# A change to a kernel

A Trainium2 kernel in raw Bass. Each change is traced through the code before it is run; then its result is given, and at the end why.

## The inputs

From the reference program:

~~~python
kernel_name = 'mk_vit_tower_postln_d4_tok_img256_r4_822c09'
~~~

The reference program's inputs, by name, type and shape:

~~~text
x: float32 [16, 3, 96, 96]
L0_tok_W: float32 [64, 768]
L0_tok_b: float32 [64]
L0_attn_ln_w: float32 [64]
L0_attn_ln_b: float32 [64]
L0_attn_Wu: float32 [64, 128]
L0_attn_bu: float32 [128]
L0_attn_Wv: float32 [64, 128]
L0_attn_bv: float32 [128]
L0_attn_Wbase: float32 [64, 128]
L0_attn_bbase: float32 [128]
L0_attn_q_w: float32 [1, 128]
L0_attn_q_b: float32 [1, 128]
L0_attn_k_w: float32 [1, 128]
L0_attn_k_b: float32 [1, 128]
L0_attn_w_rel: float32 [2047]
L0_attn_Wo: float32 [128, 64]
L0_attn_bo: float32 [64]
L0_ffn_gate_w: float32 [64, 8]
L0_ffn_gate_b: float32 [8]
L0_ffn_w1: float32 [8, 64, 256]
L0_ffn_b1: float32 [8, 256]
L0_ffn_w2: float32 [8, 256, 64]
L0_ffn_b2: float32 [8, 64]
L1_attn_nu_log: float32 [64]
L1_attn_theta_log: float32 [64]
L1_attn_gamma_log: float32 [64]
L1_attn_B_re: float32 [64, 64]
L1_attn_B_im: float32 [64, 64]
L1_attn_C_re: float32 [64, 64]
L1_attn_C_im: float32 [64, 64]
L1_ffn_router_w: float32 [8, 64]
L1_ffn_w1: float32 [8, 64, 64]
L1_ffn_b1: float32 [8, 64]
L1_ffn_w2: float32 [8, 64, 64]
L1_ffn_b2: float32 [8, 64]
L2_attn_Wq: float32 [64, 64]
L2_attn_Wk: float32 [64, 64]
L2_attn_Wv: float32 [64, 64]
L2_attn_Wo: float32 [64, 64]
L2_ffn_gamma: float32 [64]
L2_ffn_beta: float32 [64]
L2_ffn_Wr: float32 [64, 8]
L2_ffn_br: float32 [8]
L2_ffn_W1: float32 [8, 64, 128]
L2_ffn_b1: float32 [8, 128]
L2_ffn_W2: float32 [8, 128, 64]
L2_ffn_b2: float32 [8, 64]
L3_attn_W: float32 [64, 64]
L3_ffn_W1: float32 [64, 256]
L3_ffn_b1: float32 [256]
L3_ffn_Wg: float32 [256, 8]
L3_ffn_bg: float32 [8]
L3_ffn_Wd: float32 [8, 256, 64]
L3_ffn_bd: float32 [8, 64]
~~~

## The kernel

This version passes the check below. Parts that the changes do not touch are left out, as marked.

~~~python
from contextlib import ExitStack
import numpy as np
import concourse.bass as bass
from concourse import mybir
ALU = mybir.AluOpType
ACT = mybir.ActivationFunctionType
AX = mybir.AxisListType.X
F32 = mybir.dt.float32
BF16 = mybir.dt.bfloat16
I32 = mybir.dt.int32
P = 128
IMAGES, SIDE, PATCH, CHANNELS = 16, 96, 16, 3
POS = (SIDE // PATCH) ** 2
TOK = IMAGES * POS
D = 64
HALF = TOK // 2
TT, NT = 96, HALF // 96
PER = IMAGES // 2
IN_K = CHANNELS * PATCH * PATCH // P
E = 8
CAP = -(-5 * TOK // (4 * E))
MPE = 1024
HEADS, DH, TOP = 4, 16, 8
SPAD = 40
QT = 5
FT = 5
NEG = -1.0e30
EPS = 1e-5
FMAX = 3.4028234e38
PI = float(np.pi)
WIDTHS = [
# ... lines 32 to 45 left out
OFF = {}
_at = 0
for _name, _w in WIDTHS:
    OFF[_name] = (_at, _at + _w)
    _at += _w
WCOLS = _at
GROUPS = {"tok": ("tok_w", "gamma_log"), "a0": ("bu", "bo_row"), "f0": ("gate_w", "w1_0"), "f0b": ("w2_0", "w2_0"),
          "cen": ("lru_c1", "b2_2"), "r1": ("lru_b1", "w1_1"), "r2": ("wq2", "w1_2"), "r3": ("W3", "Wd")}
CONST_WIDTHS = [("ident", P), ("ident2", P), ("centre", P), ("mean", 2), ("rope_c", POS), ("rope_s", POS), ("sign", 1),
                ("first", E)]
COFF = {}
# ... lines 57 to 60 left out
CCOLS = _at
BCONST_WIDTHS = [("ones_tri", 2 * TT), ("ident", P), ("id2", D), ("selk", QT * P)]
BOFF = {}
# ... lines 64 to 66 left out
    _at += _w
BCOLS = _at
SEL1, SEL2 = 2 * E * P, E * P
SEMS = """tok_w const bconst sels maskk patch0 patch1 patch2 patch3 patch4 patch5
w_a0 w_f0 w_f0b w_cen w_r1 w_r2 w_r3
rows_c wo_c cen_c filled idrep
acc sq xc var ve rs bc hp xn
dve_step act_step pool_step
lru_exp lru_ang lru_sin lru_tab
proj_base proj_base_sw proj_v proj_u silu_base silu_v silu_u rope_in q_ready k_ready qk_done kern_ready ctx_done uc_ready
logits exp_in exp_out onehot counted comb_split comb_turned comb_t ctf_ready gates z_done act_out gated y_done
guard_read guarded
lru_u lru_w
# ... lines 80 to 84 left out
def tower(nc, patches, weights, consts, bconsts, sels, maskk, scratch, out):
    with ExitStack() as ctx:
        def sb(name, shape, dt=F32):
            return ctx.enter_context(nc.sbuf_tensor(name, shape, dt))
        S = {n: ctx.enter_context(nc.semaphore(n)) for n in SEMS}
        X = sb("patch_sb", [P, IN_K, TOK])
        WT = sb("weights_sb", [P, WCOLS])
        CT = sb("consts_sb", [P, CCOLS])
        BT = sb("bconsts_sb", [P, BCOLS], BF16)
        SL = sb("selectors", [6 * E, SEL1 + SEL2], BF16)
        def w(name, rows=P, r0=0):
            a, b = OFF[name]
            return WT[r0:r0 + rows, a:b]
        def c(name, rows=P, r0=0):
            a, b = COFF[name]
            return CT[r0:r0 + rows, a:b]
        def cb(name, rows=P, r0=0):
            a, b = BOFF[name]
            return BT[r0:r0 + rows, a:b]
        HP = sb("h", [P, HALF])
        XN = sb("xn", [P, HALF])
        XC = sb("centred", [P, HALF])
        SQ = sb("squares", [P, HALF])
        VE = sb("var_eps", [TT, 4 * NT])
        RS = sb("rstd", [TT, 4 * NT])
        mhalf = sb("minus_half", [P, 4 * NT])
        ones = sb("ones", [1, HALF])
        csum = sb("row_sums", [P, 32])
        U, B1, B2 = (sb(n, [P, TOK]) for n in ("u_sb", "base_sb", "base_sw_sb"))
        V = sb("v_sb", [P, 8, P])
        QP, QS, KP, KS = (sb(n, [P, TOK]) for n in ("qp", "qs", "kp", "ks"))
        QF, KF = sb("q_rot", [P, TOK]), sb("k_rot", [P, TOK])
        ST, KT = sb("s_biased", [P, 8, POS]), sb("kernel_T", [P, 8, POS])
        UC = sb("u_ctx", [P, TOK])
# ... lines 119 to 121 left out
        m6 = [sb(f"gate_col{i}", [P, 2 * NT]) for i in range(6)]
# ... lines 123 to 126 left out
        CTF = sb("combine_parts_T32", [6 * E, HALF])
        RING, GRING = 8, 4
        HR = sb("hidden", [P, RING, 2, HALF])
        HG = sb("hidden_gated", [P, GRING, 2, HALF])
        RY = sb("guard_y", [P, HALF])
# ... lines 132 to 141 left out
        WC, WS = sb("lru_wc", [P, TOK]), sb("lru_ws", [P, TOK])
        QA = sb("q_parts12", [P, QT * P], BF16)
        QB = sb("q_part3_sel", [P, QT * P], BF16)
        q2b = sb("q2_tmp", [D, QT * P], BF16)
        qres = sb("q_rest", [P, QT * P])
        KB = sb("k_parts_img", [P, POS * D], BF16)
        k1f = sb("k_rest", [TT, NT * P])
        kp3 = sb("k_parts_tok", [TT, 3, NT * P], BF16)
        SC = sb("scores", [P, QT, HEADS, SPAD])
        REP = sb("scores_rest", [P, QT, HEADS, SPAD])
        PR = sb("probs", [P, QT, HEADS, 64])
        top = sb("top8", [P, QT, HEADS, 8])
        d20 = [sb(f"row_stat{i}", [P, QT * HEADS]) for i in range(2)]
        PT = sb("probs_T", [P, 2, QT * P])
        VB = sb("v_blockdiag", [P, 2, IMAGES, 2 * DH])
        CX = sb("ctx2_sb", [P, HALF])
        XT = sb("x3_T", [P, HALF])
# ... lines 159 to 161 left out
        ET = sb("probs3_T", [POS, 8, P])
        HB = sb("h_by_image", [POS, PER, P])
        HH = HR[:, 0:2, :, :].rearrange("p c h n -> p c (h n)")
        G3 = sb("gates3_T", [E, FT, P])
        YM = X[:, :, :].rearrange("p k t -> p (k t)")[:, 0:FT * E * D].rearrange("p (i e d) -> p i e d", e=E, d=D)
        YR = sb("y3_sum", [P, FT, D])
        R = sb("residual", [P, FT, D])
        stat = sb("ln_stat_sb", [P, FT, 6])
        mv = sb("ln_mean_var", [P, FT, 2])
        O = sb("out_sb", [P, FT, D])
        warm = sb("table_warm", [1, 1])
        PS = ctx.enter_context(nc.psum_tensor("ps", [P, 8, 512], F32))
        ZA, ZB, G, YB, MB = 0, 2, 4, 6, 7
        def two(bank, rows=P, r0=0):
            return PS[r0:r0 + rows, bank:bank + 2, 0:HALF]
        def flat2(bank, n, rows=P):
            return PS[0:rows, bank:bank + 2, :].rearrange("p b f -> p (b f)")[:, 0:n]
        def halves(ap):
            return ap.rearrange("p (h n) -> p h n", h=2)
        psY = PS[:, YB, 0:HALF]
        psVar = PS[0:TT, G, 0:2 * NT]
# ... lines 183 to 187 left out
        def cols(t):
            return slice(t * TT, (t + 1) * TT)
        def rows(h):
            return slice(h * 64, h * 64 + 64)
        def img(b):
            return (b % 2) * 64, b // 2
        FFN = {0: (2 * E, lambda ch: ch // 2), 1: (E // 2, lambda ch: ch), 2: (E, lambda ch: ch)}
        BASE = {0: 0, 1: 2 * E, 2: 2 * E + E // 2}
        GBASE = {0: 0, 1: E, 2: E + E // 2}
        CHUNKS = 2 * E + E // 2 + E
        block = ctx.enter_context(nc.Block())
        @block.sync
        def _(sp):
            def load(group, sem):
                a, b = OFF[GROUPS[group][0]][0], OFF[GROUPS[group][1]][1]
                sp.dma_start(WT[:, a:b], weights[:, a:b]).then_inc(S[sem], 16)
            load("tok", "tok_w")
            for k in range(IN_K):
                sp.dma_start(X[:, k, :], patches[k]).then_inc(S[f"patch{k}"], 16)
            sp.dma_start(CT[:, :], consts).then_inc(S["const"], 16)
            load("a0", "w_a0")
            load("f0", "w_f0")
            sp.dma_start(BT[:, :], bconsts).then_inc(S["bconst"], 16)
            sp.dma_start(SL[:, :], sels).then_inc(S["sels"], 16)
            load("f0b", "w_f0b")
            for g in ("cen", "r1"):
                load(g, "w_" + g)
            sp.dma_start(KB[112:120, :], maskk).then_inc(S["maskk"], 16)
            for g in ("r2", "r3"):
                load(g, "w_" + g)
            for part in range(3):
                sp.wait_ge(S["k_parts"], part + 1)
                sp.dma_start(scratch[part].rearrange("(g p) e -> p g e", p=TT),
                             kp3[:, part, :].rearrange("p (g e) -> p g e", e=D)).then_inc(S["k_bounce"], 16)
            sp.wait_ge(S["k_bounce"], 3 * 16)
            sp.dma_start(KB[64:64 + 3 * IMAGES, :],
                         scratch.rearrange("a (b n) e -> (a b) (n e)", b=IMAGES)).then_inc(S["k_bcast"], 16)
            sp.wait_ge(S["hp"], 8 + FT)
            for i in range(4):
                at = (i // 2) * HALF + (i % 2) * P
                sp.dma_start(out[at:at + P, :], O[:, i, :]).then_inc(S["stored"], 16)
            for h in range(2):
                sp.dma_start(out[h * HALF + 2 * P:(h + 1) * HALF, :], O[32 * h:32 * h + 32, 4, :]).then_inc(S["stored"], 16)
            sp.wait_ge(S["stored"], 6 * 16)
        @block.gpsimd
        def _(pool):
            steps = [0]
            def link(ins):
                steps[0] += 1
                ins.then_inc(S["pool_step"], 1)
                pool.wait_ge(S["pool_step"], steps[0])
            def rstd(k):
                pool.wait_ge(S["ve"], k + 1)
                n = 4 * NT if k == 5 else 2 * NT
                pool.tensor_tensor(RS[:, 0:n], VE[:, 0:n], mhalf[0:TT, 0:n], ALU.pow).then_inc(S["rs"], 1)
            def gates32(n):
                pool.wait_ge(S["comb_t"], n + 1)
                pool.tensor_copy(CTF[:, :], CT3[:, :]).then_inc(S["ctf_ready"], 1)
            link(pool.memset(mhalf[:, :], -0.5))
            fills = [(ones[:, :], 1.0), (SC[:, :, :, :], NEG), (PR[:, :, :, SPAD:64], 0.0), (VB[:, :, :, :], 0.0),
                     (warm[:, :], 0.0), (rr[:, :], 1.0),
                     (mv[:, :, :], 1.0)]
            for n, (t, value) in enumerate(fills):
                pool.memset(t, value).then_inc(S["filled"], 1)
            pool.wait_ge(S["filled"], len(fills))
            pool.wait_ge(S["lru_exp"], 2)
            link(pool.tensor_scalar(par[:, 4:5], par[:, 2:3], 1.0 / (2 * PI), None, ALU.mult))
# ... lines 255 to 257 left out
            link(pool.tensor_scalar(par[:, 4:5], par[:, 7:8], -hi, par[:, 2:3], ALU.mult, ALU.add))
            link(pool.tensor_scalar(par[:, 4:5], par[:, 7:8], -(2 * PI - hi), par[:, 4:5], ALU.mult, ALU.add))
            pool.tensor_scalar(par[:, 4:5], par[:, 4:5], 3.1415925, -3.1415925, ALU.min, ALU.max)\
                .then_inc(S["lru_ang"], 1)
            link(pool.memset(ck[:, 0:1], 1.0))
            link(pool.memset(sk[:, 0:1], 0.0))
            link(pool.memset(rr[:, 0:TOK:POS], 0.0))
            rstd(0)
            pool.wait_ge(S["bconst"], 16)
            pool.tensor_copy(KB[0:64, :].rearrange("p (s e) -> p s e", s=POS),
                             cb("id2", 64).unsqueeze(1).to_broadcast([64, POS, D])).then_inc(S["idrep"], 1)
            pool.wait_ge(S["idrep"], 1)
            pool.tensor_copy(QB[64:120, :], cb("selk", 56, 64)).then_inc(S["idrep"], 1)
            pool.wait_ge(S["idrep"], 2)
            rstd(1)
            gates32(0)
            pool.wait_ge(S["lru_sin"], 2)
            link(pool.tensor_scalar(rr[:, :], rr[:, :], par[:, 1:2], None, ALU.mult))
            link(pool.tensor_copy(sk[:, 1:2], par[:, 5:6]))
            link(pool.tensor_scalar(tt1[:, 0:1], par[:, 6:7], par[:, 6:7], -2.0, ALU.mult, ALU.mult))
            link(pool.tensor_scalar(ck[:, 1:2], tt1[:, 0:1], 1.0, None, ALU.add))
            known = 1
            while known < POS - 1:
# ... lines 281 to 288 left out
                link(pool.tensor_tensor(ck[:, new], ck[:, new], tt1[:, 0:n], ALU.subtract))
                link(pool.tensor_tensor(sk[:, new], sk[:, new], tt2[:, 0:n], ALU.add))
                known += n
            pool.tensor_scalar(Cin[:, :], ck[:, :], par[:, 3:4], None, ALU.mult).then_inc(S["lru_tab"], 1)
            pool.tensor_scalar(Sin[:, :], sk[:, :], par[:, 3:4], c("sign"), ALU.mult, ALU.mult).then_inc(S["lru_tab"], 1)
            pool.tensor_scalar(Cout[:, :], ck[:, :], c("sign"), None, ALU.mult).then_inc(S["lru_tab"], 1)
            pool.tensor_scalar(Sout[:, :], sk[:, :], -1.0, None, ALU.mult).then_inc(S["lru_tab"], 1)
            rstd(2)
            rstd(3)
            gates32(1)
            rstd(4)
            rstd(5)
            gates32(2)
            rstd(6)
            rstd(7)
            pool.wait_ge(S["ve"], 9)
            pool.tensor_tensor(m6[5][:, 0:FT], m6[4][:, 0:FT], mhalf[:, 0:FT], ALU.pow).then_inc(S["rs"], 1)
        @block.tensor
        def _(pe):
            mm = pe.matmul
            def variance(k):
                pe.wait_ge(S["sq"], k + 1)
                for t in range(NT):
                    last = mm(psVar[:, 2 * t:2 * t + 2], SQ[:, cols(t)], c("mean"), start=True, stop=True)
                last.then_inc(S["var"], 1)
            def broadcast(dst, at):
                for t in range(NT):
                    for h in range(2):
                        last = mm(dst[rows(h), cols(t)], RS[:, at + 2 * t + h:at + 2 * t + h + 1].to_broadcast([TT, D]),
                                  c("ident", TT)[:, 0:TT], start=True, stop=True)
                last.then_inc(S["bc"], 1)
            def spread(k):
                pe.wait_ge(S["rs"], k + 1)
                broadcast(psBC, 0)
            def residual(name, stop=False):
                mm(psY, c(name), HP[:, :], start=True, stop=stop, skip_group_check=True)
            def logits(n, src, weight):
                for t in range(NT):
                    last = mm(PS[0:TT, MB, 2 * E * t:2 * E * (t + 1)], src[:, cols(t)], w(weight), start=True, stop=True)
                last.then_inc(S["logits"], 1)
            def ffn(n, src):
# ... lines 330 to 333 left out
                def up(ch):
                    z = ZA if ch % 2 == 0 else ZB
                    if ch >= 2:
                        pe.wait_ge(S["act_out"], BASE[n] + ch - 1)
                    for h in range(2):
                        last = mm(PS[:, z + h, 0:HALF], w1[rows(h), ch, :], src[rows(h), :], start=True, stop=True)
                    last.then_inc(S["z_done"], 1)
                def gate(g, before):
                    for h in range(2):
                        if before > 0:
                            pe.wait_ge(S["gated"], 2 * (BASE[n] + before - 1) + h + 1)
                        mm(PS[:, G + h, 0:HALF], sel[:, g, h, :], CT3[:, :], start=True, stop=True)\
                            .then_inc(S["gates"], 1)
                def down(ch):
                    pe.wait_ge(S["gated"], 2 * (BASE[n] + ch) + 2)
                    for h in range(2):
                        last = mm(PS[rows(h), YB, 0:HALF], w2[:, ch, :], HG[:, ch % GRING, h, :],
                                  start=False, stop=(ch == chunks - 1), skip_group_check=True)
                    last.then_inc(S["y_done"], 1)
                up(0)
                up(1)
# ... lines 355 to 381 left out
                    if ch > 0:
                        down(ch - 1)
                    if ch + 2 < chunks:
                        up(ch + 2)
                down(chunks - 1)
            pe.wait_ge(S["rows_c"], 2)
            pe.wait_ge(S["filled"], 1)
            mm(psY, w("tok_b_row", 1), ones[0:1, :], start=True, stop=False, skip_group_check=True)
            tokw = w("tok_w").rearrange("p (k d) -> p k d", k=IN_K)
            for k in range(IN_K):
                pe.wait_ge(S[f"patch{k}"], 16)
                for h in range(2):
                    last = mm(PS[rows(h), YB, 0:HALF], tokw[:, k, :], X[:, k, h * HALF:(h + 1) * HALF],
                              start=False, stop=(k == IN_K - 1), skip_group_check=True)
            last.then_inc(S["acc"], 1)
            for j in range(2):
                mm(PS[:, ZB + j, :].rearrange("p (a e) -> p a e", a=4), ones[0:1, 0:P],
# ... lines 399 to 402 left out
            pe.wait_ge(S["w_a0"], 16)
            pe.wait_ge(S["xn"], 1)
            for bank, name, sem in ((ZA, "Wbase", "proj_base"), (G, "Wbase_sw", "proj_base_sw")):
                for h in range(2):
# ... lines 407 to 434 left out
            pe.wait_ge(S["wo_c"], 1)
            pe.wait_ge(S["hp"], 1)
            residual("ident")
            mm(psY, w("bo_row", 1), ones[0:1, :], start=False, stop=False, skip_group_check=True)
            pe.wait_ge(S["uc_ready"], 1)
            for h in range(2):
                last = mm(PS[rows(h), YB, 0:HALF], w("Wo"), UC[:, h * HALF:(h + 1) * HALF],
                          start=False, stop=True, skip_group_check=True)
            last.then_inc(S["acc"], 1)
            variance(1)
            pe.wait_ge(S["xc"], 2)
            pe.wait_ge(S["w_f0"], 16)
            logits(0, XC, "gate_w")
            spread(1)
            pe.wait_ge(S["w_f0b"], 16)
            pe.wait_ge(S["hp"], 2)
            ffn(0, HP)
            pe.wait_ge(S["guard_read"], 1)
            residual("ident")
            pe.wait_ge(S["guarded"], 1)
            mm(psY, c("centre"), RY[:, :], start=False, stop=True, skip_group_check=True).then_inc(S["acc"], 1)
            variance(2)
            spread(2)
            pe.wait_ge(S["w_r1"], 16)
            pe.wait_ge(S["hp"], 3)
            for bank, name in ((ZA, "lru_b1"), (ZB, "lru_b2")):
                for h in range(2):
                    last = mm(PS[:, bank + h, 0:HALF], w(name)[rows(h), :], HP[rows(h), :], start=True, stop=True)
                last.then_inc(S["lru_u"], 1)
            pe.wait_ge(S["cen_c"], 1)
            residual("ident")
            for which, (name, src) in enumerate((("lru_c1", WC), ("lru_c2", WS))):
                pe.wait_ge(S["lru_w"], which + 1)
                for h in range(2):
                    last = mm(PS[rows(h), YB, 0:HALF], w(name), src[:, h * HALF:(h + 1) * HALF],
                              start=False, stop=(which == 1), skip_group_check=True)
            last.then_inc(S["acc"], 1)
            variance(3)
            pe.wait_ge(S["xc"], 4)
            logits(1, XC, "router_w")
            spread(3)
            pe.wait_ge(S["hp"], 4)
            ffn(1, HP)
            variance(4)
            spread(4)
            pe.wait_ge(S["w_r2"], 16)
            pe.wait_ge(S["hp"], 5)
            for t in range(NT):
                last = mm(PS[0:TT, ZA, t * P:(t + 1) * P], HP[:, cols(t)], w("wk"), start=True, stop=True)
# ... lines 484 to 529 left out
            pe.wait_ge(S["ctx2_ready"], 1)
            mm(psY, w("wo2"), CX[:, :], start=False, stop=True, skip_group_check=True).then_inc(S["acc"], 1)
            variance(5)
            pe.wait_ge(S["rs"], 6)
            broadcast(psBC2, 2 * NT)
            spread(5)
            pe.wait_ge(S["xn"], 2)
            logits(2, XN, "Wr")
            pe.wait_ge(S["hp"], 6)
            ffn(2, XN)
            variance(6)
            spread(6)
            pe.wait_ge(S["w_r3"], 16)
            pe.wait_ge(S["hp"], 7)
            mm(PS[:, ZB, 0:HALF], w("W3"), HP[:, :], start=True, stop=True).then_inc(S["x3_done"], 1)
            for b8 in range(PER):
# ... lines 546 to 564 left out
            for b8 in range(PER):
                r0 = (b8 % 2) * 64
                for h in range(2):
                    last = mm(PS[rows(h), YB, b8 * POS:(b8 + 1) * POS], HB[:, b8, rows(h)],
                              ET[:, 4 * h + b8 // 2, r0:r0 + POS], start=False, stop=True, skip_group_check=True)
            last.then_inc(S["acc"], 1)
            variance(7)
            spread(7)
            pe.wait_ge(S["hp"], 8)
            w13 = w("w1_3").rearrange("p (c f) -> p c f", c=2)
            for ch in range(2):
# ... lines 576 to 579 left out
            def tok3(i, ch):
                return HH[:, ch, i * P:min(TOK, (i + 1) * P)]
            def n3(i):
                return P if i < 4 else 64
# ... lines 584 to 613 left out
        def _(act):
            steps = [0]
            def link(ins):
                steps[0] += 1
                ins.then_inc(S["act_step"], 1)
                act.wait_ge(S["act_step"], steps[0])
            def square(k, sem, count):
                act.wait_ge(S[sem], count)
                act.activation(SQ[:, :], psY, ACT.Square).then_inc(S["sq"], 1)
            def table(func):
                act.activation(warm[:, :], warm[:, :], func)
            def hidden(n, func, chunk):
                for ch in chunk:
                    at = BASE[n] + ch
                    act.wait_ge(S["z_done"], at + 1)
                    if at >= RING:
                        act.wait_ge(S["gated"], 2 * (at - RING) + 2)
                    act.activation(HR[:, at % RING, :, :], two(ZA if ch % 2 == 0 else ZB), func,
                                   bias=w(f"b1_{n}")[:, ch:ch + 1]).then_inc(S["act_out"], 1)
            act.wait_ge(S["tok_w"], 16)
            link(act.activation(par[:, 0:1], w("nu"), ACT.Exp))
            link(act.activation(par[:, 1:2], par[:, 0:1], ACT.Exp, scale=-1.0))
            act.activation(par[:, 2:3], w("theta"), ACT.Exp).then_inc(S["lru_exp"], 1)
            act.activation(par[:, 3:4], w("gamma_log"), ACT.Exp).then_inc(S["lru_exp"], 1)
            act.wait_ge(S["lru_ang"], 1)
            act.activation(par[:, 5:6], par[:, 4:5], ACT.Sin).then_inc(S["lru_sin"], 1)
            act.activation(par[:, 6:7], par[:, 4:5], ACT.Sin, scale=0.5).then_inc(S["lru_sin"], 1)
            act.wait_ge(S["filled"], 6)
            table(ACT.Silu)
            square(0, "acc", 1)
            act.wait_ge(S["w_a0"], 16)
            act.wait_ge(S["proj_base"], 1)
            act.activation(halves(B1[:, :]), two(ZA), ACT.Silu, bias=w("bbase")).then_inc(S["silu_base"], 1)
            act.wait_ge(S["proj_base_sw"], 1)
            act.activation(halves(B2[:, :]), two(G), ACT.Silu, bias=w("bbase_sw")).then_inc(S["silu_base"], 1)
            act.wait_ge(S["silu_base"], 2)
            for dst, src, nm_ in ((QP, B1, "q_%s"), (QS, B2, "q_%s_sw"), (KP, B1, "k_%s"), (KS, B2, "k_%s_sw")):
                act.activation(dst[:, :], src[:, :], ACT.Identity, bias=w(nm_ % "b"), scale=w(nm_ % "w"))\
                   .then_inc(S["rope_in"], 1)
            act.wait_ge(S["proj_v"], 1)
            act.activation(V[:, :, :].rearrange("p q e -> p (q e)"), flat2(ZB, 8 * P), ACT.Silu)\
               .then_inc(S["silu_v"], 1)
            act.wait_ge(S["proj_u"], 1)
            act.activation(halves(U[:, :]), two(YB), ACT.Silu, bias=w("bu")).then_inc(S["silu_u"], 1)
            table(ACT.Exp)
            square(1, "acc", 2)
            act.wait_ge(S["exp_in"], 1)
            act.activation(ex[0:TT, :, :], t8[0][0:TT, :, :], ACT.Exp).then_inc(S["exp_out"], 1)
            act.wait_ge(S["w_f0"], 16)
            hidden(0, ACT.Relu, range(2 * E))
            table(ACT.Gelu)
            square(2, "acc", 3)
            square(3, "acc", 4)
            act.wait_ge(S["w_r1"], 16)
            hidden(1, ACT.Gelu, range(1))
            act.wait_ge(S["exp_in"], 2)
            act.activation(m6[2][0:TT, :], m6[1][0:TT, :], ACT.Tanh, scale=0.5).then_inc(S["exp_out"], 1)
            hidden(1, ACT.Gelu, range(1, E // 2))
            table(ACT.Exp)
            square(4, "y_done", BASE[2])
            act.wait_ge(S["v2_done"], 1)
            for hp in range(2):
                for h in range(2):
                    act.activation(VB[hp * 64:hp * 64 + POS, :, h * PER:(h + 1) * PER, hp * DH:(hp + 1) * DH],
                                   PS[hp * 64:hp * 64 + POS, G + h, 0:256].rearrange("p (b a d) -> p a b d", a=2, d=DH),
                                   ACT.Copy).then_inc(S["v2_ready"], 1)
            act.wait_ge(S["exp2_in"], 1)
            act.activation(SC[:, :, :, :], SC[:, :, :, :], ACT.Exp).then_inc(S["exp2_out"], 1)
            table(ACT.Gelu)
            act.wait_ge(S["prob2_t"], 2)
            act.activation(PT[:, 1, :], flat2(ZB, QT * P), ACT.Copy).then_inc(S["prob2_copied"], 1)
            act.wait_ge(S["ctx2_done"], 1)
            act.activation(CX[:, :].rearrange("p (b n) -> p b n", n=POS),
                           PS[:, MB, 0:PER * SPAD].rearrange("p (b n) -> p b n", n=SPAD)[:, :, 0:POS],
                           ACT.Copy).then_inc(S["ctx2_ready"], 1)
            square(5, "acc", 5)
            act.wait_ge(S["w_r2"], 16)
            hidden(2, ACT.Gelu, range(1))
            act.wait_ge(S["exp_in"], 3)
            act.activation(m6[2][0:TT, :], m6[1][0:TT, :], ACT.Tanh, scale=0.5).then_inc(S["exp_out"], 1)
            hidden(2, ACT.Gelu, range(1, E))
            table(ACT.Exp)
            square(6, "y_done", CHUNKS)
            act.wait_ge(S["x3_done"], 1)
            act.activation(XT[:, :], PS[:, ZB, 0:HALF], ACT.Copy).then_inc(S["x3_ready"], 1)
            act.wait_ge(S["h3_t"], 1)
            act.activation(HB[:, :, :].rearrange("p b d -> p (b d)"), flat2(G, PER * P, POS), ACT.Copy)\
               .then_inc(S["h3_copied"], 1)
            act.wait_ge(S["exp3_in"], 1)
            act.activation(E3[:, :, :], S3[:, :, :], ACT.Exp, scale=float(D) ** -0.5).then_inc(S["exp3_out"], 1)
            table(ACT.Gelu)
            act.wait_ge(S["p3_t"], 1)
            act.activation(ET[:, :, :].rearrange("p q t -> p (q t)"), flat2(ZB, 8 * P, POS), ACT.Copy)\
               .then_inc(S["p3_copied"], 1)
            square(7, "acc", 6)
            act.wait_ge(S["w_r3"], 16)
            for ch in range(2):
                act.wait_ge(S["z_done"], CHUNKS + ch + 1)
                for dst, a, b in ((HH[:, ch, 0:4 * P], 0, 2 * P), (HH[:, ch, 4 * P:TOK], 2 * P, HALF)):
                    act.activation(halves(dst), two(ZA if ch == 0 else ZB)[:, :, a:b], ACT.Gelu,
                                   bias=w("b1_3")[:, ch:ch + 1]).then_inc(S["h3_ready"], 1)
            table(ACT.Exp)
            act.wait_ge(S["exp_in"], 4)
            act.activation(ex[:, 0:FT, :], t8[0][:, 0:FT, :], ACT.Exp).then_inc(S["exp_out"], 1)
            act.wait_ge(S["g3_turned"], 1)
            act.activation(G3[:, 0:4, :].rearrange("p i t -> p (i t)"), PS[0:E, MB, 0:512], ACT.Copy)\
               .then_inc(S["g3_ready"], 1)
            act.wait_ge(S["g3_turned"], 2)
            act.activation(G3[:, 4, 0:64], PS[0:E, MB, 0:64], ACT.Copy).then_inc(S["g3_ready"], 1)
        @block.vector
        def _(dve):
            steps = [0]
            def step(ins):
                steps[0] += 1
                ins.then_inc(S["dve_step"], 1)
            def sync():
                dve.wait_ge(S["dve_step"], steps[0])
            def link(ins):
                step(ins)
                sync()
            def centre_rows(a, parts, groups, sem):
                x = WT[0:parts, a:a + groups * D].rearrange("p (g d) -> p g d", d=D)
                link(dve.tensor_reduce(csum[0:parts, 0:groups], x, AX, ALU.add))
                sums = csum[0:parts, 0:groups].unsqueeze(2).to_broadcast([parts, groups, D])
                dve.scalar_tensor_tensor(x, sums, -1.0 / D, x, ALU.mult, ALU.add).then_inc(S[sem], 1)
            def variance(k):
                dve.wait_ge(S["sq"], k + 1)
                dve.tensor_copy(XC[:, :], psY).then_inc(S["xc"], 1)
                dve.wait_ge(S["var"], k + 1)
                if k == 5:
                    step(dve.tensor_scalar(VE[:, 2 * NT:4 * NT], psVar, 1.0 + EPS, EPS * EPS, ALU.mult, ALU.add))
                    sync()
                dve.tensor_scalar(VE[:, 0:2 * NT], psVar, EPS, None, ALU.add).then_inc(S["ve"], 1)
            def normalise(k, dst, sem):
                dve.wait_ge(S["bc"], k + 1 if k < 5 else k + 2)
                dve.tensor_tensor(dst, XC[:, :], psBC, ALU.mult).then_inc(S[sem], 1)
            def col(x, p, n):
                return x[0:p, 0:n].unsqueeze(2).to_broadcast([p, n, E])
            def t_(x, p, n):
                return x[0:p, 0:n, :]
            def top_first(dst, score, best, tmp, mxi, p, n):
                link(dve.tensor_tensor(t_(tmp, p, n), t_(score, p, n), col(best, p, n), ALU.is_equal))
                link(dve.tensor_tensor(t_(tmp, p, n), t_(tmp, p, n),
                                       c("first", p).unsqueeze(1).to_broadcast([p, n, E]), ALU.mult))
                link(dve.tensor_reduce(mxi[0:p, 0:n], t_(tmp, p, n), AX, ALU.max))
                link(dve.tensor_tensor(t_(dst, p, n), t_(tmp, p, n), col(mxi, p, n), ALU.is_equal))
            def split_gates(n):
                link(dve.tensor_copy(comb3[:, :, 0:E], comb[0:TT, :, :]))
                link(dve.tensor_tensor(t8[1][0:TT, :, :], comb[0:TT, :, :], comb3[:, :, 0:E], ALU.subtract))
                link(dve.tensor_copy(comb3[:, :, E:2 * E], t8[1][0:TT, :, :]))
                dve.tensor_tensor(comb3[:, :, 2 * E:3 * E], t8[1][0:TT, :, :], comb3[:, :, E:2 * E],
                                  ALU.subtract).then_inc(S["comb_split"], 1)
                dve.wait_ge(S["comb_turned"], n + 1)
                dve.tensor_copy(CT3[:, :], psCT).then_inc(S["comb_t"], 1)
            def top2(n):
# ... lines 769 to 772 left out
                link(dve.tensor_reduce(m6[4][0:p, :], lg[0:p, :, :], AX, ALU.max))
                dve.tensor_tensor(m6[1][0:p, :], m6[4][0:p, :], m6[0][0:p, :], ALU.subtract).then_inc(S["exp_in"], 1)
                top_first(t8[3], lg, m6[4], t8[1], m6[3], p, k)
                dve.wait_ge(S["exp_out"], n + 1)
# ... lines 777 to 782 left out
            def gate_hidden(n):
                chunks, gate_of = FFN[n]
                for ch in range(chunks):
                    at = BASE[n] + ch
                    dve.wait_ge(S["act_out"], at + 1)
                    if at >= GRING:
                        dve.wait_ge(S["y_done"], at - GRING + 1)
                    for h in range(2):
                        dve.wait_ge(S["gates"], 2 * (GBASE[n] + gate_of(ch)) + h + 1)
                        dve.tensor_tensor(HG[:, at % GRING, h, :], HR[:, at % RING, h, :], PS[:, G + h, 0:HALF], ALU.mult)\
                           .then_inc(S["gated"], 1)
# ... lines 794 to 797 left out
            variance(0)
            dve.wait_ge(S["xc"], 1)
            step(dve.tensor_copy(HP[:, :], XC[:, :]))
            normalise(0, QF[:, 0:HALF], "hp")
            dve.wait_ge(S["hp"], 1)
            dve.tensor_scalar(XN[:, :], QF[:, 0:HALF], w("ln_w"), w("ln_b"), ALU.mult, ALU.add).then_inc(S["xn"], 1)
            dve.wait_ge(S["w_a0"], 16)
            centre_rows(OFF["Wo"][0], P, 1, "dve_step")
# ... lines 806 to 810 left out
            def imgs(x):
                return x[:, :].rearrange("p (b n) -> p b n", b=IMAGES)
            def parity(x):
                return x[:, :].rearrange("p (q a n) -> p a q n", a=2, n=POS)
# ... lines 815 to 817 left out
            link(dve.tensor_tensor(imgs(QS), imgs(QS), tab_s, ALU.mult))
            dve.tensor_tensor(QF[:, :], QP[:, :], QS[:, :], ALU.add).then_inc(S["q_ready"], 1)
            dve.wait_ge(S["rope_in"], 3)
            step(dve.tensor_tensor(imgs(KP), imgs(KP), tab_c, ALU.mult))
            dve.wait_ge(S["rope_in"], 4)
            link(dve.tensor_tensor(imgs(KS), imgs(KS), tab_s, ALU.mult))
            dve.tensor_tensor(KF[:, :], KP[:, :], KS[:, :], ALU.add).then_inc(S["k_ready"], 1)
            dve.wait_ge(S["qk_done"], 1)
            s8 = PS[:, ZA, 0:8 * POS].rearrange("p (q m) -> p q m", q=8)
            link(dve.scalar_tensor_tensor(ST[:, :, :], s8, 1.0 / MPE,
                                          w("bias_rel").unsqueeze(1).to_broadcast([P, 8, POS]), ALU.mult, ALU.add))
            dve.scalar_tensor_tensor(KT[:, :, :], ST[:, :, :], 0.0, ST[:, :, :], ALU.max, ALU.mult)\
               .then_inc(S["kern_ready"], 1)
            dve.wait_ge(S["silu_u"], 1)
            dve.wait_ge(S["ctx_done"], 1)
            dve.tensor_tensor(parity(UC), parity(U), PS[:, ZB:ZB + 2, 0:8 * POS].rearrange("p a (q n) -> p a q n", q=8),
                              ALU.mult).then_inc(S["uc_ready"], 1)
            def router(n, scaled):
                p, k = TT, 2 * NT
                dve.wait_ge(S["logits"], n + 1)
                if scaled is not None:
                    dve.wait_ge(S["rs"], scaled + 1)
                    link(dve.tensor_tensor(lg[0:p, :, :], psL, col(RS, p, k), ALU.mult))
                if n == 0:
                    link(dve.tensor_tensor(lg[0:p, :, :], lg[0:p, :, :],
                                           w("gb0", p).unsqueeze(1).to_broadcast([p, k, E]), ALU.add))
                if n == 2:
                    link(dve.tensor_tensor(lg[0:p, :, :], psL,
                                           w("br", p).unsqueeze(1).to_broadcast([p, k, E]), ALU.add))
# ... lines 847 to 856 left out
            link(dve.reciprocal(m6[3][0:TT, :], m6[2][0:TT, :]))
            link(dve.tensor_tensor(comb[0:TT, :, :], t8[2][0:TT, :, :], col(m6[3], TT, 2 * NT), ALU.mult))
            dve.wait_ge(S["counted"], 1)
            link(dve.tensor_scalar(t8[1][0:TT, :, :], psN, CAP + 0.5, None, ALU.is_lt))
            link(dve.tensor_tensor(comb[0:TT, :, :], comb[0:TT, :, :], t8[1][0:TT, :, :], ALU.mult))
            split_gates(0)
            gate_hidden(0)
            dve.wait_ge(S["w_cen"], 16)
            centre_rows(OFF["lru_c1"][0], P, (OFF["b2_2"][1] - OFF["lru_c1"][0]) // D, "cen_c")
            dve.wait_ge(S["y_done"], 2 * E)
            dve.tensor_copy(RY[:, :], psY).then_inc(S["guard_read"], 1)
            dve.wait_ge(S["guard_read"], 1)
            step(dve.tensor_scalar(np_[:, :], RY[:, :], FMAX, 1.0e4, ALU.is_gt, ALU.mult))
            step(dve.tensor_scalar(nm[:, :], RY[:, :], -FMAX, 1.0e4, ALU.is_lt, ALU.mult))
            step(dve.tensor_scalar(nf[:, :], RY[:, :], 0.0, 0.0, ALU.mult, ALU.not_equal))
            sync()
# ... lines 873 to 877 left out
            def by_image(ap):
                return ap[:, :].rearrange("p (h b n) -> p h b n", h=2, b=8)
            def over_images(tab):
                return tab[:, :].unsqueeze(1).unsqueeze(1).to_broadcast([P, 2, 8, POS])
# ... lines 882 to 898 left out
            def by_half(x):
                return x.rearrange("p (h t e) -> p h t e", h=2, t=NT)
# ... lines 901 to 906 left out
            def slots(x, r0=0, n=P):
                return x[r0:r0 + n, :].rearrange("p (j h r) -> p h j r", j=QT, h=2)
# ... lines 909 to 939 left out
            def row20(x):
                return x.unsqueeze(2).to_broadcast([P, QT * HEADS, SPAD])
# ... lines 942 to 951 left out
            variance(5)
            dve.wait_ge(S["bc"], 6)
            link(dve.tensor_tensor(XN[:, :], XC[:, :], psBC2, ALU.mult))
            dve.tensor_scalar(XN[:, :], XN[:, :], w("gam2"), w("bet2"), ALU.mult, ALU.add).then_inc(S["xn"], 1)
            normalise(5, HP[:, :], "hp")
            router(2, None)
# ... lines 958 to 963 left out
            def row3(x):
                return x[:, :].rearrange("p (h q) -> p h q", h=2).unsqueeze(3).to_broadcast([P, 2, 4, POS])
            def by3(x):
                return x[:, :, :].rearrange("p (h q) m -> p h q m", h=2)
# ... lines 968 to 978 left out
            link(dve.tensor_reduce(m6[0][:, 0:FT], lg[:, 0:FT, :], AX, ALU.max))
            dve.tensor_tensor(t8[0][:, 0:FT, :], lg[:, 0:FT, :], col(m6[0], P, FT), ALU.subtract).then_inc(S["exp_in"], 1)
            top_first(t8[2], lg, m6[0], t8[1], m6[1], P, FT)
            dve.wait_ge(S["exp_out"], 4)
            link(dve.tensor_reduce(m6[2][:, 0:FT], ex[:, 0:FT, :], AX, ALU.add))
            link(dve.reciprocal(m6[3][:, 0:FT], m6[2][:, 0:FT]))
            dve.tensor_tensor(comb[:, 0:FT, :], t8[2][:, 0:FT, :], col(m6[3], P, FT), ALU.mult).then_inc(S["comb3_done"], 1)
            dve.wait_ge(S["comb3_done"], 1)
            for i in range(FT):
# ... lines 988 to 994 left out
            for i in range(FT):
                p = P if i < 4 else 64
                link(dve.tensor_tensor(R[0:p, i, :], YR[0:p, i, :], PS[0:p, YB, i * D:(i + 1) * D], ALU.add))
                dve.bn_stats(stat[0:p, i, :], R[0:p, i, :]).then_inc(S["ln_stat"], 1)
            dve.wait_ge(S["ln_stat"], FT)
            for i in range(FT):
                p = P if i < 4 else 64
                dve.bn_aggr(mv[0:p, i, :], stat[0:p, i, :]).then_inc(S["ln_aggr"], 1)
            dve.wait_ge(S["ln_aggr"], FT)
            dve.tensor_scalar(m6[4][:, 0:FT], mv[:, :, 1], EPS, None, ALU.add).then_inc(S["ve"], 1)
            dve.wait_ge(S["rs"], 9)
            for i in range(FT):
                p = P if i < 4 else 64
                dve.tensor_scalar(O[0:p, i, :], R[0:p, i, :], mv[0:p, i, 0:1], m6[5][0:p, i:i + 1],
                                  ALU.subtract, ALU.mult).then_inc(S["hp"], 1)
def _constants():
    cst = np.zeros((P, CCOLS), np.float32)
    bcs = np.zeros((P, BCOLS), np.float32)
    def put(dst, off, name, a, r0=0):
        s, e = off[name]
        dst[r0:r0 + a.shape[0], s:e] = a.reshape(a.shape[0], -1)
# ... lines 1016 to 1026 left out
    put(cst, COFF, "first", np.tile(E - np.arange(E), (P, 1)))
# ... lines 1028 to 1033 left out
    put(bcs, BOFF, "selk", np.tile((np.arange(IMAGES)[:, None] == image) & real, (3, 1)).astype(np.float32), 64)
# ... lines 1035 to 1046 left out
def _pack(i):
    pk = np.zeros((P, WCOLS), np.float32)
    def put(name, a, r0=0):
        s, e = OFF[name]
        pk[r0:r0 + a.shape[0], s:e] = a.reshape(a.shape[0], -1)
    def col(name, a):
        put(name, a.reshape(-1, 1))
    def both(name, a):
        put(name, a)
        put(name, a, 64)
    def diag(name, a):
        r, n = a.shape
        s, e = OFF[name]
        pk[0:r, s:s + n] = a
        pk[r:2 * r, s + n:e] = a
    def over(name, a):
        put(name, np.tile(a.reshape(1, -1), (P, 1)))
    def swap(a):
        return np.concatenate([a[..., 64:], a[..., :64]], -1)
    put("tok_w", i["L0_tok_W"].T.reshape(IN_K, P, D).transpose(1, 0, 2))
    put("tok_b_row", np.tile(i["L0_tok_b"], 2).reshape(1, -1))
# ... lines 1068 to 1086 left out
    put("bo_row", np.tile(i["L0_attn_bo"], 2).reshape(1, -1))
    def parts(name, b2):
        diag(name, np.tile(b2, (3, 1)))
# ... lines 1090 to 1126 left out
def kernel(**inputs):
# ... lines 1128 to 1142 left out
    args = [nc.dram_tensor(n, a.shape, mybir.dt.from_np(a.dtype), kind="ExternalInput").ap()
            for n, a in arrays.items()]
    scratch = nc.dram_tensor("k_scratch", (3, TOK, D), BF16, kind="Internal").ap()
    out = nc.dram_tensor("out_0", (TOK, D), F32, kind="ExternalOutput").ap()
# ... lines 1147 to 1150 left out
~~~

## The check

Each version is built for the chip and then run in the instruction-level simulator with its race detector on. The run must end, and the outputs must be finite and agree with the reference within bounds. A version can fail by a data race, a semaphore race, a deadlock, NaN or inf, wrong values, a read of memory that it has not written, or a refusal by the build. The simulator fills memory that was never written with NaN and refuses most reads of bytes that still belong to an earlier tile.

## Change 1, to the kernel above

~~~diff
--- before.py
+++ after.py
@@ -70,7 +70,7 @@
 SEMS = """tok_w const bconst sels maskk patch0 patch1 patch2 patch3 patch4 patch5
 w_a0 w_f0 w_f0b w_cen w_r1 w_r2 w_r3
 rows_c wo_c cen_c filled idrep
-acc sq xc var ve rs bc hp xn
+acc sq xc var sd rs bc hp xn
 dve_step act_step pool_step
 lru_exp lru_ang lru_sin lru_tab
 proj_base proj_base_sw proj_v proj_u silu_base silu_v silu_u rope_in q_ready k_ready qk_done kern_ready ctx_done uc_ready
@@ -105,9 +105,9 @@
         XN = sb("xn", [P, HALF])
         XC = sb("centred", [P, HALF])
         SQ = sb("squares", [P, HALF])
-        VE = sb("var_eps", [TT, 4 * NT])
+        SD = sb("std", [P, 4 * NT])
         RS = sb("rstd", [TT, 4 * NT])
-        mhalf = sb("minus_half", [P, 4 * NT])
+        eps = sb("eps", [P, 2])
         ones = sb("ones", [1, HALF])
         csum = sb("row_sums", [P, 32])
         U, B1, B2 = (sb(n, [P, TOK]) for n in ("u_sb", "base_sb", "base_sw_sb"))
@@ -236,15 +236,10 @@
                 steps[0] += 1
                 ins.then_inc(S["pool_step"], 1)
                 pool.wait_ge(S["pool_step"], steps[0])
-            def rstd(k):
-                pool.wait_ge(S["ve"], k + 1)
-                n = 4 * NT if k == 5 else 2 * NT
-                pool.tensor_tensor(RS[:, 0:n], VE[:, 0:n], mhalf[0:TT, 0:n], ALU.pow).then_inc(S["rs"], 1)
             def gates32(n):
                 pool.wait_ge(S["comb_t"], n + 1)
                 pool.tensor_copy(CTF[:, :], CT3[:, :]).then_inc(S["ctf_ready"], 1)
-            link(pool.memset(mhalf[:, :], -0.5))
-            fills = [(ones[:, :], 1.0), (SC[:, :, :, :], NEG), (PR[:, :, :, SPAD:64], 0.0), (VB[:, :, :, :], 0.0),
+            fills = [(eps[:, 0:1], EPS), (eps[:, 1:2], EPS * EPS), (ones[:, :], 1.0), (SC[:, :, :, :], NEG), (PR[:, :, :, SPAD:64], 0.0), (VB[:, :, :, :], 0.0),
                      (warm[:, :], 0.0), (rr[:, :], 1.0),
                      (mv[:, :, :], 1.0)]
             for n, (t, value) in enumerate(fills):
@@ -262,14 +257,12 @@
             link(pool.memset(ck[:, 0:1], 1.0))
             link(pool.memset(sk[:, 0:1], 0.0))
             link(pool.memset(rr[:, 0:TOK:POS], 0.0))
-            rstd(0)
             pool.wait_ge(S["bconst"], 16)
             pool.tensor_copy(KB[0:64, :].rearrange("p (s e) -> p s e", s=POS),
                              cb("id2", 64).unsqueeze(1).to_broadcast([64, POS, D])).then_inc(S["idrep"], 1)
             pool.wait_ge(S["idrep"], 1)
             pool.tensor_copy(QB[64:120, :], cb("selk", 56, 64)).then_inc(S["idrep"], 1)
             pool.wait_ge(S["idrep"], 2)
-            rstd(1)
             gates32(0)
             pool.wait_ge(S["lru_sin"], 2)
             link(pool.tensor_scalar(rr[:, :], rr[:, :], par[:, 1:2], None, ALU.mult))
@@ -293,16 +286,8 @@
             pool.tensor_scalar(Sin[:, :], sk[:, :], par[:, 3:4], c("sign"), ALU.mult, ALU.mult).then_inc(S["lru_tab"], 1)
             pool.tensor_scalar(Cout[:, :], ck[:, :], c("sign"), None, ALU.mult).then_inc(S["lru_tab"], 1)
             pool.tensor_scalar(Sout[:, :], sk[:, :], -1.0, None, ALU.mult).then_inc(S["lru_tab"], 1)
-            rstd(2)
-            rstd(3)
             gates32(1)
-            rstd(4)
-            rstd(5)
             gates32(2)
-            rstd(6)
-            rstd(7)
-            pool.wait_ge(S["ve"], 9)
-            pool.tensor_tensor(m6[5][:, 0:FT], m6[4][:, 0:FT], mhalf[:, 0:FT], ALU.pow).then_inc(S["rs"], 1)
         @block.tensor
         def _(pe):
             mm = pe.matmul
@@ -385,7 +370,7 @@
                         up(ch + 2)
                 down(chunks - 1)
             pe.wait_ge(S["rows_c"], 2)
-            pe.wait_ge(S["filled"], 1)
+            pe.wait_ge(S["filled"], 3)
             mm(psY, w("tok_b_row", 1), ones[0:1, :], start=True, stop=False, skip_group_check=True)
             tokw = w("tok_w").rearrange("p (k d) -> p k d", k=IN_K)
             for k in range(IN_K):
@@ -620,6 +605,11 @@
             def square(k, sem, count):
                 act.wait_ge(S[sem], count)
                 act.activation(SQ[:, :], psY, ACT.Square).then_inc(S["sq"], 1)
+                act.wait_ge(S["var"], k + 1)
+                if k == 5:
+                    act.activation(SD[0:TT, 2 * NT:4 * NT], psVar, ACT.Sqrt, bias=eps[0:TT, 1:2], scale=1.0 + EPS)\
+                       .then_inc(S["sd"], 1)
+                act.activation(SD[0:TT, 0:2 * NT], psVar, ACT.Sqrt, bias=eps[0:TT, 0:1]).then_inc(S["sd"], 1)
             def table(func):
                 act.activation(warm[:, :], warm[:, :], func)
             def hidden(n, func, chunk):
@@ -638,9 +628,10 @@
             act.wait_ge(S["lru_ang"], 1)
             act.activation(par[:, 5:6], par[:, 4:5], ACT.Sin).then_inc(S["lru_sin"], 1)
             act.activation(par[:, 6:7], par[:, 4:5], ACT.Sin, scale=0.5).then_inc(S["lru_sin"], 1)
-            act.wait_ge(S["filled"], 6)
+            act.wait_ge(S["filled"], 9)
+            table(ACT.Sqrt)
+            square(0, "acc", 1)
             table(ACT.Silu)
-            square(0, "acc", 1)
             act.wait_ge(S["w_a0"], 16)
             act.wait_ge(S["proj_base"], 1)
             act.activation(halves(B1[:, :]), two(ZA), ACT.Silu, bias=w("bbase")).then_inc(S["silu_base"], 1)
@@ -655,22 +646,25 @@
                .then_inc(S["silu_v"], 1)
             act.wait_ge(S["proj_u"], 1)
             act.activation(halves(U[:, :]), two(YB), ACT.Silu, bias=w("bu")).then_inc(S["silu_u"], 1)
+            table(ACT.Sqrt)
+            square(1, "acc", 2)
             table(ACT.Exp)
-            square(1, "acc", 2)
             act.wait_ge(S["exp_in"], 1)
             act.activation(ex[0:TT, :, :], t8[0][0:TT, :, :], ACT.Exp).then_inc(S["exp_out"], 1)
             act.wait_ge(S["w_f0"], 16)
             hidden(0, ACT.Relu, range(2 * E))
-            table(ACT.Gelu)
+            table(ACT.Sqrt)
             square(2, "acc", 3)
             square(3, "acc", 4)
+            table(ACT.Gelu)
             act.wait_ge(S["w_r1"], 16)
             hidden(1, ACT.Gelu, range(1))
             act.wait_ge(S["exp_in"], 2)
             act.activation(m6[2][0:TT, :], m6[1][0:TT, :], ACT.Tanh, scale=0.5).then_inc(S["exp_out"], 1)
             hidden(1, ACT.Gelu, range(1, E // 2))
+            table(ACT.Sqrt)
+            square(4, "y_done", BASE[2])
             table(ACT.Exp)
-            square(4, "y_done", BASE[2])
             act.wait_ge(S["v2_done"], 1)
             for hp in range(2):
                 for h in range(2):
@@ -679,7 +673,7 @@
                                    ACT.Copy).then_inc(S["v2_ready"], 1)
             act.wait_ge(S["exp2_in"], 1)
             act.activation(SC[:, :, :, :], SC[:, :, :, :], ACT.Exp).then_inc(S["exp2_out"], 1)
-            table(ACT.Gelu)
+            table(ACT.Sqrt)
             act.wait_ge(S["prob2_t"], 2)
             act.activation(PT[:, 1, :], flat2(ZB, QT * P), ACT.Copy).then_inc(S["prob2_copied"], 1)
             act.wait_ge(S["ctx2_done"], 1)
@@ -687,13 +681,15 @@
                            PS[:, MB, 0:PER * SPAD].rearrange("p (b n) -> p b n", n=SPAD)[:, :, 0:POS],
                            ACT.Copy).then_inc(S["ctx2_ready"], 1)
             square(5, "acc", 5)
+            table(ACT.Gelu)
             act.wait_ge(S["w_r2"], 16)
             hidden(2, ACT.Gelu, range(1))
             act.wait_ge(S["exp_in"], 3)
             act.activation(m6[2][0:TT, :], m6[1][0:TT, :], ACT.Tanh, scale=0.5).then_inc(S["exp_out"], 1)
             hidden(2, ACT.Gelu, range(1, E))
+            table(ACT.Sqrt)
+            square(6, "y_done", CHUNKS)
             table(ACT.Exp)
-            square(6, "y_done", CHUNKS)
             act.wait_ge(S["x3_done"], 1)
             act.activation(XT[:, :], PS[:, ZB, 0:HALF], ACT.Copy).then_inc(S["x3_ready"], 1)
             act.wait_ge(S["h3_t"], 1)
@@ -701,11 +697,12 @@
                .then_inc(S["h3_copied"], 1)
             act.wait_ge(S["exp3_in"], 1)
             act.activation(E3[:, :, :], S3[:, :, :], ACT.Exp, scale=float(D) ** -0.5).then_inc(S["exp3_out"], 1)
-            table(ACT.Gelu)
+            table(ACT.Sqrt)
             act.wait_ge(S["p3_t"], 1)
             act.activation(ET[:, :, :].rearrange("p q t -> p (q t)"), flat2(ZB, 8 * P, POS), ACT.Copy)\
                .then_inc(S["p3_copied"], 1)
             square(7, "acc", 6)
+            table(ACT.Gelu)
             act.wait_ge(S["w_r3"], 16)
             for ch in range(2):
                 act.wait_ge(S["z_done"], CHUNKS + ch + 1)
@@ -715,11 +712,14 @@
             table(ACT.Exp)
             act.wait_ge(S["exp_in"], 4)
             act.activation(ex[:, 0:FT, :], t8[0][:, 0:FT, :], ACT.Exp).then_inc(S["exp_out"], 1)
+            table(ACT.Sqrt)
             act.wait_ge(S["g3_turned"], 1)
             act.activation(G3[:, 0:4, :].rearrange("p i t -> p (i t)"), PS[0:E, MB, 0:512], ACT.Copy)\
                .then_inc(S["g3_ready"], 1)
             act.wait_ge(S["g3_turned"], 2)
             act.activation(G3[:, 4, 0:64], PS[0:E, MB, 0:64], ACT.Copy).then_inc(S["g3_ready"], 1)
+            act.wait_ge(S["ln_aggr"], FT)
+            act.activation(SD[:, 0:FT], mv[:, :, 1], ACT.Sqrt, bias=eps[:, 0:1]).then_inc(S["sd"], 1)
         @block.vector
         def _(dve):
             steps = [0]
@@ -739,11 +739,9 @@
             def variance(k):
                 dve.wait_ge(S["sq"], k + 1)
                 dve.tensor_copy(XC[:, :], psY).then_inc(S["xc"], 1)
-                dve.wait_ge(S["var"], k + 1)
-                if k == 5:
-                    step(dve.tensor_scalar(VE[:, 2 * NT:4 * NT], psVar, 1.0 + EPS, EPS * EPS, ALU.mult, ALU.add))
-                    sync()
-                dve.tensor_scalar(VE[:, 0:2 * NT], psVar, EPS, None, ALU.add).then_inc(S["ve"], 1)
+                dve.wait_ge(S["sd"], k + 1 if k < 5 else k + 2)
+                n = 4 * NT if k == 5 else 2 * NT
+                dve.reciprocal(RS[:, 0:n], SD[0:TT, 0:n]).then_inc(S["rs"], 1)
             def normalise(k, dst, sem):
                 dve.wait_ge(S["bc"], k + 1 if k < 5 else k + 2)
                 dve.tensor_tensor(dst, XC[:, :], psBC, ALU.mult).then_inc(S[sem], 1)
@@ -828,6 +826,8 @@
                                           w("bias_rel").unsqueeze(1).to_broadcast([P, 8, POS]), ALU.mult, ALU.add))
             dve.scalar_tensor_tensor(KT[:, :, :], ST[:, :, :], 0.0, ST[:, :, :], ALU.max, ALU.mult)\
                .then_inc(S["kern_ready"], 1)
+            dve.wait_ge(S["w_cen"], 16)
+            centre_rows(OFF["lru_c1"][0], P, (OFF["b2_2"][1] - OFF["lru_c1"][0]) // D, "cen_c")
             dve.wait_ge(S["silu_u"], 1)
             dve.wait_ge(S["ctx_done"], 1)
             dve.tensor_tensor(parity(UC), parity(U), PS[:, ZB:ZB + 2, 0:8 * POS].rearrange("p a (q n) -> p a q n", q=8),
@@ -861,8 +861,6 @@
             link(dve.tensor_tensor(comb[0:TT, :, :], comb[0:TT, :, :], t8[1][0:TT, :, :], ALU.mult))
             split_gates(0)
             gate_hidden(0)
-            dve.wait_ge(S["w_cen"], 16)
-            centre_rows(OFF["lru_c1"][0], P, (OFF["b2_2"][1] - OFF["lru_c1"][0]) // D, "cen_c")
             dve.wait_ge(S["y_done"], 2 * E)
             dve.tensor_copy(RY[:, :], psY).then_inc(S["guard_read"], 1)
             dve.wait_ge(S["guard_read"], 1)
@@ -1001,7 +999,8 @@
                 p = P if i < 4 else 64
                 dve.bn_aggr(mv[0:p, i, :], stat[0:p, i, :]).then_inc(S["ln_aggr"], 1)
             dve.wait_ge(S["ln_aggr"], FT)
-            dve.tensor_scalar(m6[4][:, 0:FT], mv[:, :, 1], EPS, None, ALU.add).then_inc(S["ve"], 1)
+            dve.wait_ge(S["sd"], 10)
+            dve.reciprocal(m6[5][:, 0:FT], SD[:, 0:FT]).then_inc(S["rs"], 1)
             dve.wait_ge(S["rs"], 9)
             for i in range(FT):
                 p = P if i < 4 else 64
~~~

### Trace

1. Hunks in order.
 - `SEMS`: `ve` becomes `sd`.
 - Buffers: `VE` [96, 4·NT] and `mhalf` go. `SD` [128, 4·NT] and `eps` [128, 2] come.
 - Pool: `rstd(0..7)`, the final pow and the `mhalf` memset go. `fills` grows from 7 to 9.
 - PE: `filled` 1 becomes 3.
 - ACT `square`: adds a wait on `var` and one or two Sqrt activations from `psVar` (bank 4, partitions 0-95) into `SD`.
 - ACT: `filled` 6 becomes 9, `table(...)` calls are moved and added, and a last Sqrt reads `mv`.
 - DVE `variance`: waits `sd`, then `reciprocal` into `RS`.
 - DVE: the "cen" `centre_rows` moves ahead of the `uc_ready` product.
 - DVE end: waits `sd` 10, then `reciprocal` into `m6[5]`.

2. Semaphore `sd`. ACT alone increments it. For k=0..4 it reaches 1..5. For k=5 it reaches 6 and 7. For k=6 and 7 it reaches 8 and 9, and the last Sqrt makes 10. DVE waits `k + 1 if k < 5 else k + 2`, giving 1..5, then 7, 8, 9, then 10. The counts agree. `rs` gets eight increments from `variance` and one at the end, so `rs` 9 is met, as are PE's `k + 1` waits.

3. `filled`. `ones` is now the third fill, so PE's 3 covers it. ACT's 9 covers `eps`, `warm` and `mv`. Pool itself waits `len(fills)` = 9 before it increments `lru_ang`, and ACT waits `lru_ang` first. Pool's wait for `lru_exp` 2 is fed by ACT before that. No cycle.

4. Does ACT's new wait on `var` deadlock? For k=1, PE goes from `acc` 2 straight to `variance(1)`, which waits only `sq` 2. `square` increments `sq` before it waits. For k=4, `y_done` BASE[2] is followed by `variance(4)`. For k=7, `acc` 6 is followed by `variance(7)`. The k=0 neighbours are partly left out (lines 399-402). In the printed lines every wait is fed.

5. Can PE overwrite bank G while ACT reads `psVar`? After `variance(1)` PE writes logits to MB, then `spread(1)` waits `rs` 2, which follows `sd` 2, which follows the Sqrt. For k=5, `rs` 6 follows both Sqrts (`sd` 7). DVE's concurrent `XC` copy reads bank 6, not bank 4. The Trainium skill says colliding engines must share a bank and quadrant, so these do not collide.

6. `SD` and `RS` reuse. ACT writes `SD` for k+1 only after an `acc` or `y_done` that PE raises after `spread(k)`, which waits `rs`, DVE's completed read of `SD`. `RS` is rewritten after `normalise` waited `bc`, so PE's reads are over. The last write to `SD[:, 0:FT]` waits `ln_aggr`, which DVE raises after its k=7 work. All 128 rows of `mv` were filled with 1.0, so rows 64-127 of group 4 are written.

7. Operands. Sqrt takes a [96,1] or [128,1] fp32 bias. `SD[0:TT, 0:n]` matches `RS[:, 0:n]` at 96 rows. The k=5 form sqrt(var·(1+EPS) + EPS²) is the old expression. `reciprocal` of a positive number stays finite. `warm` starts at 0 and goes through Sqrt, Silu, Sqrt, Exp and so on, staying at or above 0, so no NaN.

8. Moved `centre_rows`. It waits `w_cen`, which SP issues before any wait of its own. `csum` is written under `link` before use. PE waits `cen_c` as before, and the signal now comes earlier. The removed Pool waits on `ve` protected `VE` and `m6[4]`. `gates32` still waits `comb_t`.

9. `warm` is a location that each `table(func)` reads and writes, with no increment and no wait of its own. Are successive tables ordered? Around square 0: the table is followed by `Square`, which raises `sq`, PE raises `var`, and ACT waits for it before the next table. That is a round trip. For Silu to Sqrt, `act.wait_ge(S["silu_base"], 2)` gives one. For Exp to Sqrt after `hidden(0)`, `z_done` of later chunks depends on `act_out` of earlier ones. These hold.

10. The end of the stream: `square(7, ...)`, `table(ACT.Gelu)`, four Gelu activations, `table(ACT.Exp)`, `exp_in` 4, the `ex` activation, `table(ACT.Sqrt)`. In the old text Gelu stood ahead of `square(7)`, whose `sq` fed the chain to `hp` 8 and `z_done`, so ACT had a return signal before `table(ACT.Exp)`. Now Gelu stands after `square(7)` and its `sd` increment. The printed waits after it are `w_r3` and `z_done`; PE's way there is `rs` 8, `bc`, `hp` 8, all stemming from `sd` 9, raised before Gelu. Nothing printed returns a completion.

11. The Exp to Sqrt pair is firmer. `table(ACT.Exp)` has no increment. Before `table(ACT.Sqrt)` ACT waits only `exp_in` 4, and no ACT increment lies between Exp and that wait. So no signal that ACT waits on can follow the Exp table's completion. The `ex` activation increments `exp_out`, yet ACT does not wait on it. Thus `table(ACT.Sqrt)` reads `warm[:, :]` after an unwaited write of it.

12. Does ACT's queue order close this? The Trainium skill calls ScalarE's queue strict FIFO, which orders issue. It also reports a ScalarE accumulator output read stale by the next op's scale without a semaphore, and says one intervening op removed that case on VectorE. `ex` does intervene here, so silicon may be clean, but no wait orders the bytes. The kernel's own ACT code waits for same-engine results: `link(act.activation(par[:, 0:1] ...))` before `par[:, 1:2]`, and `silu_base` 2 before reading `B1`.

13. A similar doubt arises at `table(ACT.Exp)` after `square(4)` up to `table(ACT.Sqrt)` after `exp2_out`. Only `v2_ready` could return through `exp2_in`, and PE lines 484-529 are left out, so that stays open.

14. Weighing: values, counts and bank ordering look sound. What remains is `warm`, a read after write on ACT with no semaphore between, present on every schedule at the final Exp/Sqrt pair and likely at Gelu/Exp. The value is a dummy, so only the race detector would notice. The forecast is a data race on `warm`, with real doubt whether the detector counts back-to-back work of one in-order engine.

Verdict before the run: it fails with a data race (chance of passing: 45 in 100).

### Result

The version failed with a data race.

~~~text
RaceCondition: Single-core race (core 0)
READ(table_warm) without proper synchronization with prior op WRITE(table_warm) which is Activation instruction #54, but this READ is only synchronized with Activation instructions through #53.
Prior Instruction I-1067 : ACT Activation out=[dt.float32@table_warm_set:[[1, 1], [1, 1]]] in=[dt.float32@table_warm_set:[[1, 1], [1, 1]], 0, 1, 0] func=ActivationFunctionType.Exp 
Current Instruction I-1075 : ACT Activation out=[dt.float32@table_warm_set:[[1, 1], [1, 1]]] in=[dt.float32@table_warm_set:[[1, 1], [1, 1]], 0, 1, 0] func=ActivationFunctionType.Sqrt 
  Fil
~~~

## Trying a fix

Step 11 found the mechanism; the reported pair is step 13's. Counting ACT's activations, #53 is the k=4 Sqrt into `SD`, #54 (I-1067) `table(ACT.Exp)`, and I-1075 `table(ACT.Sqrt)` after `exp2_out`. The added Sqrt table exposes it. Every `table` needs its completion waited for. The tail is cut.

~~~diff
--- before.py
+++ after.py
@@ -612,5 +612,5 @@
                 act.activation(SD[0:TT, 0:2 * NT], psVar, ACT.Sqrt, bias=eps[0:TT, 0:1]).then_inc(S["sd"], 1)
             def table(func):
-                act.activation(warm[:, :], warm[:, :], func)
+                link(act.activation(warm[:, :], warm[:, :], func))
             def hidden(n, func, chunk):
                 for ch in chunk:
~~~

Each table now raises `act_step` and ACT waits for the running total, so every later read or write of `warm` follows the finished one, at the Gelu/Exp and final Exp/Sqrt pairs too. The two earlier `link` calls are in the same count, and the wait needs only ACT's own completion, so no cycle arises. The remaining risk is a second fault hidden by this one, perhaps around `psVar` or left-out lines; the traced `sd`, `rs` and `filled` counts make that less likely. Chance of passing: 86 in 100.

The patched version passed the check.

The run confirms that waiting for each table clears the race; the patched version was not run on a chip. The patch cures the fault but adds more order than needed: pairs such as those in step 9 already had a return signal, and the patch adds a wait at all 16 tables. Correction to "The added Sqrt table exposes it": that call replaces `table(ACT.Gelu)` in place. The Exp table's move past `square(4, ...)` exposes it.

## Why change 1 failed

The checker's rule for ACT is that a read must follow a signalled completion, of the prior write to the same bytes or of a later compute instruction on that engine, or an explicit drain between the two, even when both accesses are on one engine.

In the passing kernel `table(ACT.Exp)` stood before `square(4, "y_done", BASE[2])`. The later `sq` increment carried its completion back through PE and DVE before the next table. The lines that raise `exp2_in` are left out, so that return path is inferred from the passing run and from the message, which puts the read after #53, the k=4 Sqrt, but not after #54. Change 1 put the Exp table behind the square and its `sd`. After it, the four `VB` copies raise `v2_ready`, but ACT's wait on `exp2_in` evidently does not follow them, and the `SC` Exp raises `exp2_out`, for which ACT does not wait. The function of the next table plays no part, since a Gelu table there would read the same `warm[:, :]`.

No printed line takes `warm` into an output, so a stale dummy would harm no result on a chip; chip behaviour is not run.

The trace in hindsight. The forecast was right. It had the right buffer and mechanism, but its lead pair was another one. Steps 10 and 11 hold and gave the mechanism, while the reported pair is the one step 13 left open, resting on left-out PE and DVE lines. The message settles that `v2_ready` does not return through `exp2_in`. Step 14 puts the final pair first and omits the open one. The final pair and Gelu/Exp, the latter likely, were never reported, since the check stopped earlier; in the patched version both are ordered by `act_step`. Step 14's doubt whether the detector counts work of one in-order engine is settled for ACT in this checker: it does.

To carry over. When an unsignalled instruction on a shared scratch location is moved past the signalled instruction behind it, check that some later increment still returns to its engine before the next access to that location.
